# A change to a kernel

A Trainium2 kernel in Tile for eight cores. Each change is traced through the code before it is run; then its result is given, and at the end why.

## The inputs

From the reference program:

~~~python
kernel_name = 'mk_decoder_postln_d1_seqx_r4_f95a65'
~~~

The reference program's inputs, by name, type and shape, before any split over the cores:

~~~text
x: bfloat16 [4, 512, 256]
ctx_768: bfloat16 [4, 512, 192]
L0_attn_W_qkv: bfloat16 [3072, 256]
L0_attn_W_out: bfloat16 [256, 1024]
L0_attn_b_out: bfloat16 [256]
L0_xattn_w_q: bfloat16 [256, 1024]
L0_xattn_w_k: bfloat16 [192, 1024]
L0_xattn_w_v: bfloat16 [192, 1024]
L0_xattn_w_o: bfloat16 [1024, 256]
L0_xattn_b_o: bfloat16 [256]
L0_ffn_gate_w: bfloat16 [8, 256]
L0_ffn_gate_up_proj: bfloat16 [8, 256, 512]
L0_ffn_down_proj: bfloat16 [8, 256, 256]
~~~

## The kernel

This version passes the check below. Parts that the changes do not touch are left out, as marked.

~~~python
from concourse import mybir
import concourse.bass as bass
from concourse.masks import make_identity
A = mybir.AluOpType
AF = mybir.ActivationFunctionType
AX = mybir.AxisListType
f32, f16, bf = mybir.dt.float32, mybir.dt.float16, mybir.dt.bfloat16
i32 = mybir.dt.int32
Z0 = 1.3316
GAIN = 1.0 / 88
NPASS = 6
GROUPS = ((0, 8), (8, 8))
ACT_HEADS = (2, 2)
BIG = 2.0 ** 100
def input_shard_spec():
    return {
        "x": (("core_a", "core_b"), None, None),
        "ctx_768": (("core_a", "core_b"), None, None),
    }
class Buf:
    def __init__(self, ap):
        self.ap, self.writer, self.readers = ap, None, []
    def __getitem__(self, k):
        return self.ap[k]
class Plan:
    def __init__(self):
        self.ops = []
    def op(self, eng, cost, fn, r=(), w=(), lag=0.0, bias=0.0, alts=()):
        deps = set()
        for b in r:
            if b.writer is not None:
                deps.add(b.writer)
        for b in w:
            if b.writer is not None:
                deps.add(b.writer)
            deps.update(b.readers)
        i = len(self.ops)
        deps.discard(i)
        self.ops.append([[(eng, cost, fn)] + list(alts), deps, lag, bias])
        for b in w:
            b.writer, b.readers = i, []
        for b in r:
            b.readers.append(i)
        return i
    def issue(self):
        n = len(self.ops)
        succ = [[] for _ in range(n)]
        left = [0] * n
        for i, o in enumerate(self.ops):
            left[i] = len(o[1])
            for d in o[1]:
                succ[d].append(i)
        rank = [0.0] * n
        for i in range(n - 1, -1, -1):
            alts, _, lag, bias = self.ops[i]
            rank[i] = min(c for _, c, _ in alts) + 0.1 + lag + bias + max([rank[j] for j in succ[i]] or [0.0])
        hop = {"V": 0.13, "A": 0.05, "P": 0.1, "T": 0.0, "D": 0.0}
        free = {e: 0.0 for e in hop}
        done = {}
        ready = []
        for i in range(n):
            if not left[i]:
                ready.append(i)
        order = []
        def at(i, e):
            return max([done[d][0] + (hop[e] if done[d][1] == e else 0.2) for d in self.ops[i][1]] or [0.0])
        start = {}
        while len(order) < n:
            for i in ready:
                if i not in start:
                    start[i] = [(e, c, fn, at(i, e)) for e, c, fn in self.ops[i][0]]
            cand = []
            for i in ready:
                e, c, fn, a = min(start[i], key=lambda q: max(free[q[0]], q[3]) + q[1] + (1.0 if q[0] == "V" and free["V"] > 25 else 0.0))
                cand.append((max(free[e], a), i, e, c, fn, a))
            t, _, e, _, _, _ = min(cand, key=lambda q: q[0])
            t, i, e, c, fn, a = max((q for q in cand if q[2] == e and q[0] <= t), key=lambda q: rank[q[1]])
            ready.remove(i)
            order.append((t, e, c, fn))
            free[e] = t + c
            done[i] = (t + c + self.ops[i][2], e)
            for j in succ[i]:
                left[j] -= 1
                if not left[j]:
                    ready.append(j)
        self.order = [q[:3] for q in order]
        for q in order:
            q[3]()
def kernel(tc, ins, outs):
# ... lines 90 to 93 left out
    V_, S_, P_, T_ = nc.vector, nc.scalar, nc.gpsimd, nc.tensor
    with tc.sbuf_pool(name="w", bufs=1) as wp, tc.psum_pool(name="ps", bufs=1) as pp:
# ... lines 96 to 98 left out
        def W(shape, name, dt=bf):
            return wp.tile(shape, dt, name=name)
        def B(shape, name, dt=bf):
            return Buf(W(shape, name, dt))
        def parts(t, n):
            return [Buf(t[:, k]) for k in range(n)]
        class Ring:
            def __init__(self, n, shape, name, dt, pool=None):
                self.b = [Buf((pool or wp).tile(shape, dt, name=f"{name}_{k}")) for k in range(n)]
                self.k = 0
            def get(self):
                self.k += 1
                return self.b[(self.k - 1) % len(self.b)]
# ... lines 112 to 127 left out
        sel = W([8, 8, 128], "sel", f16)
        nc.gpsimd.tensor_copy(sel[:], ident16[0:8, 0:8].rearrange("p (a o) -> p a o", o=1).broadcast_to([8, 8, 128]))
        KT = W([128, 8, 512], "KT", f32); QT = W([128, 8, 256], "QT", f32)
        V = W([128, 4, 16, 65], "V", f16); KT2 = W([128, 8, 512], "KT2", f16); V2 = W([128, 4, 16, 65], "V2", f16)
        nc.gpsimd.memset(V[:, :, :, 64:65], 1.0)
        nc.gpsimd.memset(V2[:, :, :, 64:65], 1.0)
        KTb = parts(KT, 8); QTb = parts(QT, 8); KT2b = parts(KT2, 8)
        Vb = [[Buf(None) for _ in range(2)] for _ in range(4)]; V2b = [[Buf(None) for _ in range(2)] for _ in range(4)]
        rS = Ring(2, [128, 512], "pS", f32, pp)
        counts = [pp.tile([128, 8, 64], f32, name=f"cnt{k}") for k in range(2)]
        countb = [parts(c, 8) for c in counts]
        rTS = Ring(2, [128, 512], "pT", f32, pp)
        rO = Ring(1, [128, 512], "pO", f32, pp)
        rTO = Ring(1, [128, 512], "pTO", f32, pp)
        NG = len(GROUPS)
        S32 = [[B([128, 512], f"S32_{g}_{k}", f32) for k in range(GROUPS[g][1])] for g in range(NG)]
        T16 = [[B([128, 512], f"T16_{g}_{k}", f16) for k in range(GROUPS[g][1])] for g in range(NG)]
        rM = [Ring(2, [128, 512], f"M{g}", f16) for g in range(NG)]
        rMb = [Ring(2, [128, 512], f"Mb{g}", bf) for g in range(NG)]
        rY = [Ring(1, [128, 512], f"Y{g}", f32) for g in range(NG)]
        rE = [Ring(2, [128, 512], f"e{g}", f16) for g in range(NG)]
        rMK = Ring(2, [128, 512], "mk", f16)
        rJ = Ring(1, [128, 512], "junk", f16)
        rP = Ring(2, [128, 2, 512], "p", f16)
        rOb = [Ring(2, [128, 128], f"O{k}", f16) for k in range(2)]
        rE2 = Ring(3, [128, 4, 128], "ex", bf)
        sm = [{n: Ring(3, [128, GROUPS[g][1]], f"{n}{g}", f32) for n in ("c", "d", "t", "aw", "dm", "u", "pr", "fl", "gn", "nt", "sg")} for g in range(NG)]
        m8 = [W([128, GROUPS[g][1], 8], f"m8_{g}", f32) for g in range(NG)]; m8b = [parts(m8[g], GROUPS[g][1]) for g in range(NG)]
        oh = [B([128, GROUPS[g][1], 8], f"oh_{g}", f32) for g in range(NG)]
        thr = [Ring(2, [128, GROUPS[g][1]], f"thr{g}", f32) for g in range(NG)]
        chk = W([128, 96], "chk", f32)
        qi = [[Buf(chk[:, it * 16 + h0:it * 16 + h0 + n]) for h0, n in GROUPS] for it in range(2)]
        rcs = [[Buf(chk[:, 32 + w_ * 32 + it * 16:48 + w_ * 32 + it * 16]) for it in range(2)] for w_ in range(2)]
        chk_users = [b_ for l_ in qi for b_ in l_]
        isg = W([128, 2, 16], "isg", f32); isgb = [Buf(None) for _ in GROUPS]
        nbias = W([128, 2, 16], "nbias", f32); nbb = [Buf(None) for _ in GROUPS]
        yt = [B([128, 256], f"y{it}") for it in range(2)]
        ptp = tc.sbuf_pool(name="ptp", bufs=1)
        ptpool = ptp.__enter__()
        rPT = Ring(2, [128, 8, 128], "pTs", f16, ptpool)
        early = early_cm.__enter__()
        def E(shape, name, dt=bf):
            return Buf(early.tile(shape, dt, name=name))
        xT = E([128, 2, 512], "xT"); xqT = E([128, 2, 256], "xqT"); cT = E([128, 2, 512], "cT"); cTb = [Buf(None), Buf(None)]
        WT = early.tile([128, 2, 3072], bf, name="WT")
        WTb = {n: Buf(None) for n in ("k0", "q0", "k1", "q1", "v")}
# ... lines 174 to 179 left out
        def dma(cost, out, in_, w, tr=False):
            f = nc.sync.dma_start_transpose if tr else nc.sync.dma_start
            op("D", cost, lambda: f(out=out, in_=in_), w=[w], lag=1.7, bias=1000.0)
        def wt(n, a, b):
            dma(.3 + (b - a) * .00175, WT[:, :, a:b], Wqkv[a:b, :], WTb[n], True)
# ... lines 185 to 204 left out
        def mms(out, pairs):
            def go():
                for k, (l, r) in enumerate(pairs):
                    T_.matmul(out, lhsT=l, rhs=r, start=k == 0, stop=k == len(pairs) - 1)
            return go
        def copy_any(dst, src, eng, r, w, n=512):
            op("A", .05 + n * .84e-3, lambda: S_.copy(dst, src), r=r, w=w, alts=[("V", .07 + n * 1.04e-3, lambda: V_.tensor_copy(dst, src))])
        def project_qk(hg):
# ... lines 213 to 217 left out
            QH = QHb.ap[:].bitcast(f16).rearrange("p (a b) -> p a b", a=4)
# ... lines 219 to 221 left out
                def covmm():
                    for m in range(2):
                        mms(pc[:, m * 256:(m + 1) * 256], [(xn[:, t, m * 128:(m + 1) * 128], xn[:, t, :]) for t in range(4)])()
# ... lines 225 to 234 left out
                def qmm(ps=ps, b2=b2, m=m):
                    for h in range(m):
                        blk = b0 + b2 + h
                        mms(ps[:, h * 256:(h + 1) * 256], [(WT[:, k, blk * 128:(blk + 1) * 128], xqT[:, k, :]) for k in range(2)])()
# ... lines 239 to 247 left out
            def grammm(ps=ps):
                for b in range(nb):
                    mms(ps[:, b * 128:(b + 1) * 128], [(WT[:, k, 1024 + (b0 + b) * 128:1152 + (b0 + b) * 128], wcov[:, k, b * 128:(b + 1) * 128]) for k in range(2)])()
            op("T", .13 * nb, grammm, r=[wcov, kn], w=[ps])
            op("V", .07 + nb * .135, lambda ps=ps: V_.tensor_tensor(gram[:, 0:nb, :], ps[:, 0:nb * 128].rearrange("p (a b) -> p a b", a=nb), bdiag[:].rearrange("p (o b) -> p o b", o=1).broadcast_to([128, nb, 128]), A.mult), r=[ps], w=[gram])
# ... lines 253 to 255 left out
                def umm(ps=ps, b2=b2, m=m):
                    for h in range(m):
                        blk = b0 + b2 + h
                        T_.matmul(ps[:, h * 256:(h + 1) * 256], lhsT=gram[:, b2 + h, :], rhs=QH[:, b2 + h, :], start=True, stop=True)
                op("T", .115 * m, umm, r=[gram, QHb], w=[ps])
                op("V", .07 + m * .27, lambda ps=ps, b2=b2, m=m: V_.tensor_tensor(zv[:, b2:b2 + m, :], ps[:, 0:m * 256].rearrange("p (a b) -> p a b", a=m), QT[:, b0 + b2:b0 + b2 + m, :], A.mult), r=[ps] + QTb[b0 + b2:b0 + b2 + m], w=[zb])
            pk = rTO.get()
            def stat():
                for it in range(2):
                    for b in range(nb):
                        c_ = it * 8 + b * 2
                        T_.matmul(pk[:, c_:c_ + 2], lhsT=zv[:, b, it * 128:(it + 1) * 128], rhs=bones[:], start=True, stop=True)
# ... lines 268 to 270 left out
            op("V", .08, lambda: V_.tensor_scalar(vs[:], pk[:, 0:16].rearrange("p (a b) -> p a b", a=2)[:, :, 0:nh], 1e-20, None, A.max), r=[pk], w=[vs])
            op("V", .08, lambda: V_.tensor_scalar(ri[:], vs[:].bitcast(i32), 1, None, A.logical_shift_right), r=[vs], w=[ri])
            op("V", .08, lambda: V_.tensor_scalar(rj[:], ri[:], -1.0, 1597463007.0, A.mult, A.add), r=[ri], w=[rj])
            op("V", .08, lambda: V_.tensor_tensor(ry[:], rj[:].bitcast(f32), rj[:].bitcast(f32), A.mult), r=[rj], w=[ry])
            op("V", .08, lambda: V_.tensor_tensor(ry[:], ry[:], vs[:], A.mult), r=[vs], w=[ry])
            op("V", .08, lambda: V_.tensor_scalar(ry[:], ry[:], -0.5, 1.5, A.mult, A.add), w=[ry])
            op("V", .08, lambda: V_.tensor_tensor(isg[:, :, hs], ry[:], rj[:].bitcast(f32), A.mult), r=[ry, rj], w=[isgb[hg]])
            op("V", .08, lambda: V_.scalar_tensor_tensor(nbias[:, :, hs], vs[:], -Z0 / 16, isg[:, :, hs], A.mult, A.mult), r=[vs, isgb[hg]], w=[nbb[hg]])
        def project_v():
            for tk in range(4):
                for hh in range(2):
                    ps = rTS.get()
                    op("T", .45, mms(ps[:], [(xT[:, k, tk * 128:(tk + 1) * 128], WT[:, k, 2048 + hh * 512:2560 + hh * 512]) for k in range(2)]), r=[xT, WTb["v"]], w=[ps])
                    op("A", .48, lambda ps=ps, tk=tk, hh=hh: S_.activation(V[:, tk, hh * 8:(hh + 1) * 8, 0:64], ps[:].rearrange("p (a b) -> p a b", a=8), AF.Relu), r=[ps], w=[Vb[tk][hh]], alts=[("V", .6, lambda ps=ps, tk=tk, hh=hh: V_.tensor_scalar(V[:, tk, hh * 8:(hh + 1) * 8, 0:64], ps[:].rearrange("p (a b) -> p a b", a=8), 0.0, None, A.max))])
# ... lines 285 to 296 left out
            def gt():
                for k in range(2):
                    T_.transpose(pgb[:, k * 8:(k + 1) * 8], gwn[:, k * 128:(k + 1) * 128], ident[0:8, 0:8])
            op("T", .1, gt, r=[gwn], w=[pg])
            op("V", .08, lambda: V_.tensor_copy(gT[:], pgb[:, 0:16].rearrange("p (a b) -> p a b", a=2)), r=[pg], w=[gT])
        def load_late():
            def go():
                early_cm.__exit__(None, None, None)
                late_box["cm"] = tc.sbuf_pool(name="late", bufs=1, reuse_waits="tile")
                late = late_box["cm"].__enter__()
                late_box["gup"] = late.tile([128, 8, 2, 512], bf, name="gup"); late_box["dwn"] = late.tile([128, 8, 2, 256], bf, name="dwn")
                nc.sync.dma_start(out=late_box["gup"][:], in_=ins["L0_ffn_gate_up_proj"].rearrange("e (k p) q -> p e k q", p=128))
                nc.sync.dma_start(out=late_box["dwn"][:], in_=ins["L0_ffn_down_proj"].rearrange("e (k p) q -> p e k q", p=128))
            op("D", 9.5, go, r=early_users, w=early_users + [moe_w], lag=1.7)
# ... lines 311 to 316 left out
                def smm(ss=ss, blk=blk):
                    for o_ in range(2):
                        hp = slice(o_ * 64, o_ * 64 + 64)
                        T_.matmul(ss[o_][:], lhsT=QT[hp, blk, isl], rhs=KT[hp, blk, :], start=True, stop=True)
# ... lines 321 to 326 left out
                    op("P", .66, lambda T=T, S=S, sc=sc: P_.tensor_scalar(T[:], S[:], sc, -Z0, A.mult, A.add), r=[S, isgb[hg]], w=[T],
                       alts=[("A", .71, lambda T=T, S=S, sc=sc: S_.activation(T[:], S[:], AF.Identity, bias=mz[:], scale=sc)),
                             ("V", .4, lambda T=T, S=S, sc=sc: V_.tensor_scalar(T[:], S[:], sc, -Z0, A.mult, A.add))])
        thr_of = {}
        def search(it, hg):
            t = dp = g = None
            get = lambda n: sm[hg][n].get()
            def vop(fn, r, w):
                op("V", .077, fn, r=r, w=[w])
            cnt = counts[hg]
            NH = GROUPS[hg][1]
            for p in range(NPASS):
# ... lines 339 to 353 left out
                ND = NH - ACT_HEADS[hg] if 0 < p and not last else NH
# ... lines 355 to 363 left out
                for hh in range(ND):
                    M = (rMb if last else rM)[hg].get()
                    T = T16[hg][hh]
                    if p == 0:
                        op("V", .202, lambda M=M, T=T: V_.tensor_scalar(M[:], T[:], 0.0, None, A.is_ge), r=[T], w=[M])
                    elif not last:
                        op("V", .263, lambda M=M, T=T, t=t, hh=hh: V_.tensor_scalar(M[:], T[:], t[:, hh:hh + 1], None, A.is_ge), r=[T, t], w=[M])
                    else:
                        op("V", .263, lambda M=M, T=T, t=t, hh=hh: V_.tensor_scalar(M[:], T[:], t[:, hh:hh + 1], -BIG, A.is_ge, A.mult), r=[T, t], w=[M])
                    idn = ident if last else ident16
                    op("T", .29, mms(cnt[:, hh, :], [(idn[:], M[:, k * 64:(k + 1) * 64]) for k in range(8)]), r=[M], w=[countb[hg][hh]])
                    if last:
                        Y = rY[hg].get()
                        op("P", 1.11, lambda Y=Y, M=M, hh=hh: P_.tensor_tensor(Y[:], S32[hg][hh][:], M[:], A.add), r=[S32[hg][hh], M], w=[Y])
                        op("V", .602, lambda Y=Y, hh=hh: V_.max(m8[hg][:, hh, :], Y[:]), r=[Y], w=[m8b[hg][hh]])
                op("V", .075 * ND, lambda c=c, ND=ND: V_.tensor_reduce(c[:, 0:ND], cnt[:, 0:ND, :], AX.X, A.add), r=countb[hg][0:ND], w=[c])
# ... lines 380 to 405 left out
            op("V", .13, lambda: V_.tensor_tensor(o8[:], iota8[:, 0:NH, :], q[:].rearrange("p (a o) -> p a o", o=1).broadcast_to([128, NH, 8]), A.is_equal), r=[q], w=[o8])
            op("V", .13, lambda: V_.tensor_tensor(o8[:], o8[:], m8[hg][:], A.mult), r=m8b[hg], w=[o8])
            op("V", .13, lambda: V_.tensor_reduce(th[:], o8[:], AX.X, A.add), r=[o8], w=[th])
            thr_of[it, hg] = th
        def attend(it, hg):
            th = thr_of[it, hg]
            for hh in range(GROUPS[hg][1]):
# ... lines 413 to 418 left out
                    op("V", .663, lambda p=p, S=S, e=e, hh=hh: V_.scalar_tensor_tensor(p[:, hh % 2, :], S[:], th[:, hh:hh + 1], e[:], A.is_ge, A.mult), r=[S, th, e], w=[p])
                else:
                    mk = rMK.get()
                    op("V", .396, lambda mk=mk, S=S, hh=hh: V_.tensor_scalar(mk[:], S[:], th[:, hh:hh + 1], None, A.is_ge), r=[S, th], w=[mk])
                    op("P", 1.11, lambda p=p, mk=mk, e=e, hh=hh: P_.tensor_tensor(p[:, hh % 2, :], mk[:], e[:], A.mult), r=[mk, e], w=[p])
# ... lines 424 to 428 left out
                pov = po.ap[:, 0:130].rearrange("p (a b) -> p a b", a=2)
                def av(pov=pov, pT=pT, h=h):
                    for k in range(2):
                        mms(pov[:, k, :], [(pT[:, k * 4 + j, :], V[:, j, h - 1 + k, :]) for j in range(4)])()
                op("T", .32, av, r=[pT] + [Vb[j][h // 8] for j in range(4)], w=[po])
                norm_heads(it, 0, pov, po, h - 1)
        def norm_heads(it, w_, pov, po, h0):
            c0 = 32 + w_ * 32 + it * 16 + h0
            rc = Buf(None)
            chk_users.append(rc)
            rcv = chk[:, c0:c0 + 2].rearrange("p (a o) -> p a o", o=1)
            ob = rOb[w_].get()
            op("V", .08, lambda: V_.reciprocal(rcv, pov[:, :, 64:65]), r=[po], w=[rc])
            op("V", .21, lambda: V_.tensor_tensor(ob[:].rearrange("p (a b) -> p a b", a=2), pov[:, :, 0:64], rcv.broadcast_to([128, 2, 64]), A.mult), r=[po, rc], w=[ob])
            ot, otb = OTt[w_], OTb[w_]
            pt = rTS.get()
            ptv = pt.ap[:].bitcast(f16)[:, 0:128]
            op("T", .07, lambda: T_.transpose(ptv, ob[:], ident16[:]), r=[ob], w=[pt])
            dv = ot[:, h0 // 2, :]
            op("A", .16, lambda: S_.copy(dv, ptv), r=[pt], w=[otb[h0 // 2]], alts=[("V", .14, lambda: V_.tensor_copy(dv, ptv))])
        OTt = [W([128, 8, 128], f"OT{k}", f16) for k in range(2)]
        OTb = [[Buf(None) for _ in range(8)] for _ in range(2)]
        tb = {}
        def tl(shape, name, dt=f32, n=1):
            if name not in tb:
                tb[name] = Ring(n, shape, "t_" + name, dt)
            return tb[name].get()
        def transpose_cols(src, srcb, n, eng="A"):
            pt = rTS.get()
            ptv = pt.ap[:].bitcast(f16)
            def go():
                for k in range(n):
                    T_.transpose(ptv[:, k * 128:(k + 1) * 128], src[:, k * 128:(k + 1) * 128], ident16[:])
            op("T", .065 * n, go, r=srcb, w=[pt])
            dst = tl([128, n, 128], f"tc{n}", f16, 1 if n == 8 else 3)
            dv, sv = dst[:], ptv[:, 0:n * 128].rearrange("p (a b) -> p a b", a=n)
            op("A", .05 + n * .1075, lambda: S_.copy(dv, sv), r=[pt], w=[dst], alts=[("V", .07 + n * .066, lambda: V_.tensor_copy(dv, sv))])
            return dst
        def layernorm(r, o, o16=None):
            st = tl([128, 6], "st"); mv = tl([128, 2], "mv"); rs = tl([128, 1], "rs")
            op("V", .33, lambda: V_.bn_stats(st[:], r[:]), r=[r], w=[st])
            op("V", .08, lambda: V_.bn_aggr(mv[:], st[:]), r=[st], w=[mv])
            op("P", .15, lambda: P_.tensor_tensor(rs[:], mv[:, 1:2], eps[:], A.add), r=[mv], w=[rs])
            op("P", .5, lambda: P_.tensor_tensor(rs[:], rs[:], mh[:], A.pow), w=[rs])
            for d in ([o16] if o16 else []) + [o]:
                op("V", .33, lambda d=d: V_.tensor_scalar(d[:], r[:], mv[:, 0:1], rs[:], A.subtract, A.mult), r=[r, mv, rs], w=[d])
        def proj(w_, w, resid, name):
            po = rTO.get()
            ot = OTt[w_]
            op("T", 8 * .115, mms(po[:, 0:256], [(ot[:, k, :], w[:, k, :]) for k in range(8)]), r=OTb[w_] + [w], w=[po])
            r = tl([128, 256], name)
            op("V", .34, lambda: V_.tensor_tensor(r[:], po[:, 0:256], resid[:], A.add), r=[po, resid], w=[r])
            return r
        def tail(it):
            xb = tl([128, 256], "xb")
            op("P", .63, lambda: P_.tensor_tensor(xb[:], xq[:, it, :], bo1[:], A.add), r=[xq, bo1], w=[xb])
# ... lines 485 to 494 left out
                def q2mm(ps=ps, b4=b4):
                    for b in range(4):
                        blk = b4 * 4 + b
                        mms(ps[:, b * 128:(b + 1) * 128], [(wq[:, k, blk * 128:(blk + 1) * 128], x1T[:, k, :]) for k in range(2)])()
                op("T", .5, q2mm, r=[wq, x1T], w=[ps])
                copy_any(Q2[:, b4 * 4:b4 * 4 + 4, :], ps[:].rearrange("p (a b) -> p a b", a=4), "AV"[b4], [ps], [q2b[b4]])
            for h in range(16):
                hp = slice((h % 2) * 64, (h % 2) * 64 + 64)
                s = rTS.get()
                def s2(s=s, h=h, hp=hp):
                    for j in range(4):
                        T_.matmul(s[:, j * 128:(j + 1) * 128], lhsT=KT2[hp, h // 2, j * 128:(j + 1) * 128], rhs=Q2[hp, h // 2, :], start=True, stop=True)
# ... lines 507 to 527 left out
            def vop(fn, r, w):
                op("V", .077, fn, r=r, w=[w])
# ... lines 530 to 542 left out
            R = tl([128, 8, 128], "R", f16); rb = tl_parts.setdefault("R", [Buf(None), Buf(None)])
            for e4 in range(2):
                ps = rTS.get()
                def rmm(ps=ps, e4=e4):
                    for e_ in range(4):
                        T_.matmul(ps[:, e_ * 128:(e_ + 1) * 128], lhsT=sel[:, e4 * 4 + e_, :], rhs=rT[:], start=True, stop=True)
# ... lines 549 to 551 left out
            for e_ in range(8):
# ... lines 553 to 555 left out
                ps = rTS.get()
                def gu(ps=ps, e_=e_, b0=0, rhs=x2T):
                    gup = late_box["gup"]
                    for b in range(b0, b0 + 2):
                        mms(ps[:, b * 128:(b + 1) * 128], [(gup[:, e_, k, b * 128:(b + 1) * 128], rhs[:, k, :]) for k in range(2)])()
# ... lines 561 to 568 left out
                op("V", .335, lambda hg=hg, hh=hh, ps=ps: V_.tensor_tensor(hh[:], hg[:].rearrange("p (a b) -> p a b", a=2), ps[:, 256:512].rearrange("p (a b) -> p a b", a=2), A.mult), r=[hg, ps, ub], w=[hh])
                def dn(hh=hh, e_=e_):
                    for k in range(2):
                        T_.matmul(pd[:, 0:256], lhsT=hh[:, k, :], rhs=late_box["dwn"][:, e_, k, :], start=e_ == 0 and k == 0, stop=e_ == 7 and k == 1)
# ... lines 573 to 579 left out
        def widen():
            extra = []
            for g in range(NG):
                b_ = Buf(counts[g][:].rearrange("p a b -> p (a b)"))
                b_.readers = sorted({i_ for c_ in countb[g] for i_ in c_.readers + [c_.writer] if i_ is not None})
                extra.append(b_)
            wide.b = rTS.b + rS.b + extra[0:1]
            wideo.b = rTO.b + extra[1:2]
# ... lines 588 to 598 left out
        tail(0)
        for g in range(NG):
            search(1, g)
        for g in range(NG):
            attend(1, g)
        widen()
# ... lines 605 to 607 left out
        def exact():
            gup, dwn = late_box["gup"], late_box["dwn"]
            psn = [0]
            banks = [b_.ap for b_ in wide.b[0:4]] + [rO.b[0].ap, wideo.b[0].ap]
            def bank():
                psn[0] += 1
                return banks[psn[0] % 4]
            def ps_s(dt=f32, n=512):
                return bank()[:, 0:n]
            def ps_t(dt=bf, n=1024):
                return bank()[:].bitcast(dt)
            def ps_o(n=512):
                psn[0] += 1
                return banks[4 + psn[0] % 2][:, 0:n]
            def evict(dst, src):
                nc.scalar.copy(dst, src)
            class sb:
                wide_ = [b_.ap for g_ in S32 for b_ in g_]
                half_ = [b_.ap for g_ in T16 for b_ in g_]
                held, cur, col = {}, None, 512
                @classmethod
                def place(cls, n, dt):
                    if dt == f16 and n <= 512:
                        return cls.half_.pop()[:, 0:n]
                    words = n if dt == f32 else n // 2
                    if cls.col + words > 512:
                        cls.cur, cls.col = cls.wide_.pop(), 0
                    v_ = cls.cur[:, cls.col:cls.col + words]
                    cls.col += words
                    return v_ if dt == f32 else v_.bitcast(dt)
                @classmethod
                def tile(cls, shape, dt, name, tag=None, bufs=1):
                    n = 1
                    for q_ in shape[1:]:
                        n *= q_
                    if name not in cls.held:
                        cls.held[name] = [0, [cls.place(n, dt) for _ in range(2 if name == "tc2" else 1)]]
                    h_ = cls.held[name]
                    h_[0] += 1
                    v_ = h_[1][h_[0] % len(h_[1])]
                    return v_ if len(shape) == 2 else v_.rearrange("p (a b) -> p a b", a=shape[1])
            def transpose_cols(src, n):
                pt = ps_t(f16)
                for k in range(n):
                    nc.tensor.transpose(pt[:, k * 128:(k + 1) * 128], src[:, k * 128:(k + 1) * 128], ident16[:])
                dst = sb.tile([128, n, 128], f16, name=f"tc{n}", tag=f"tc{n}")
                evict(dst[:], pt[:, 0:n * 128].rearrange("p (a b) -> p a b", a=n))
                return dst
            def layernorm(r, out_dt, name):
                st = sb.tile([128, 6], f32, name="st"); mv = sb.tile([128, 2], f32, name="mv"); rs = sb.tile([128, 1], f32, name="rs")
                nc.vector.bn_stats(st[:], r[:])
                nc.vector.bn_aggr(mv[:], st[:])
                nc.gpsimd.tensor_tensor(rs[:], mv[:, 1:2], eps[:], A.add)
                nc.gpsimd.tensor_tensor(rs[:], rs[:], mh[:], A.pow)
                o = sb.tile([128, 256], out_dt, name=name)
                nc.vector.tensor_scalar(o[:], r[:], mv[:, 0:1], rs[:], A.subtract, A.mult)
                return o
            def norm_heads(O, po, h0):
                rc = sb.tile([128, 4, 1], f32, name="rc")
                nc.vector.reciprocal(rc[:], po[:, :, 64:65])
                nc.vector.tensor_tensor(O[:, h0 * 64:(h0 + 4) * 64].rearrange("p (a b) -> p a b", a=4), po[:, :, 0:64], rc[:].broadcast_to([128, 4, 64]), A.mult)
            def proj(O, w, resid):
                OT = transpose_cols(O, 8)
                po = ps_o(256)
                for k in range(8):
                    nc.tensor.matmul(po[:], lhsT=OT[:, k, :], rhs=w[:, k, :], start=k == 0, stop=k == 7)
                r = sb.tile([128, 256], f32, name="r")
                nc.vector.tensor_tensor(r[:], po[:], resid[:], A.add)
                return r
            for it in range(2):
                isl = slice(it * 128, (it + 1) * 128)
                xb = sb.tile([128, 256], f32, name="xb")
                nc.gpsimd.tensor_tensor(xb[:], xq[:, it, :], bo1[:], A.add)
                O = sb.tile([128, 1024], f16, name="O")
                for h in range(16):
                    hp = slice((h % 2) * 64, (h % 2) * 64 + 64)
                    s = ps_s()
                    nc.tensor.matmul(s[:], lhsT=QT[hp, h // 2, isl], rhs=KT[hp, h // 2, :], start=True, stop=True)
                    sf = sb.tile([128, 512], f32, name="sf")
                    sg = sb.tile([128, 512], f32, name="sg")
                    nc.scalar.copy(sf[:], s[:])
                    m8 = sb.tile([128, 7, 8], f32, name="m8")
                    cur = sf
                    for rnd in range(7):
                        nc.vector.max(m8[:, rnd, :], cur[:])
                        if rnd < 6:
                            nc.vector.match_replace(out=sg[:], in_to_replace=m8[:, rnd, :], in_values=cur[:], imm_value=-3e38)
                            cur = sg
                    nm = sb.tile([128, 1], f32, name="nm")
                    nc.vector.tensor_scalar(nm[:], m8[:, 0, 0:1], -1.0 / 16, None, A.mult)
                    e = sb.tile([128, 512], f16, name="e")
                    nc.scalar.activation(e[:], s[:], AF.Exp, bias=nm[:], scale=1.0 / 16)
                    p = sb.tile([128, 512], f16, name="p")
                    nc.vector.scalar_tensor_tensor(p[:], sf[:], m8[:, 6, 2:3], e[:], A.is_ge, A.mult)
                    pT = transpose_cols(p, 4)
                    if h % 4 == 0:
                        po = ps_o(260).rearrange("p (a b) -> p a b", a=4)
                    for j in range(4):
                        nc.tensor.matmul(po[:, h % 4, :], lhsT=pT[:, j, :], rhs=V[:, j, h, :], start=j == 0, stop=j == 3)
                    if h % 4 == 3:
                        norm_heads(O, po, h - 3)
                r1 = proj(O, WoT, xb)
                x1 = layernorm(r1, f32, "x1")
                x1b = sb.tile([128, 256], f16, name="x1b")
                nc.scalar.copy(x1b[:], x1[:])
                xr = sb.tile([128, 256], f32, name="xr")
                nc.gpsimd.tensor_tensor(xr[:], x1[:], bo2[:], A.add)
                x1T = transpose_cols(x1b, 2)
                Q2 = sb.tile([128, 8, 128], f16, name="Q2")
                for b4 in range(2):
                    ps = ps_s()
                    for b in range(4):
                        blk = b4 * 4 + b
                        for k in range(2):
                            nc.tensor.matmul(ps[:, b * 128:(b + 1) * 128], lhsT=wq[:, k, blk * 128:(blk + 1) * 128], rhs=x1T[:, k, :], start=k == 0, stop=k == 1)
                    evict(Q2[:, b4 * 4:b4 * 4 + 4, :], ps[:].rearrange("p (a b) -> p a b", a=4))
                O2 = sb.tile([128, 1024], f16, name="O2")
                for h in range(16):
                    hp = slice((h % 2) * 64, (h % 2) * 64 + 64)
                    s = ps_s()
                    nc.tensor.matmul(s[:], lhsT=Q2[hp, h // 2, :], rhs=KT2[hp, h // 2, :], start=True, stop=True)
                    nm = sb.tile([128, 1], f32, name="nm2")
                    nc.vector.tensor_reduce(nm[:], s[:], AX.X, A.max)
                    nc.vector.tensor_scalar(nm[:], nm[:], -1.0 / 8, None, A.mult)
                    e = sb.tile([128, 512], f16, name="e")
                    nc.scalar.activation(e[:], s[:], AF.Exp, bias=nm[:], scale=1.0 / 8)
                    pT = transpose_cols(e, 4)
                    if h % 4 == 0:
                        po = ps_o(260).rearrange("p (a b) -> p a b", a=4)
                    for j in range(4):
                        nc.tensor.matmul(po[:, h % 4, :], lhsT=pT[:, j, :], rhs=V2[:, j, h, :], start=j == 0, stop=j == 3)
                    if h % 4 == 3:
                        norm_heads(O2, po, h - 3)
                r2 = proj(O2, wo, xr)
                x2 = layernorm(r2, f32, "x2")
                x2b = sb.tile([128, 256], f16, name="x2b")
                nc.scalar.copy(x2b[:], x2[:])
                x2l = sb.tile([128, 256], f16, name="x2l")
                nc.gpsimd.tensor_tensor(x2l[:], x2[:], x2b[:], A.subtract)
                x2T = transpose_cols(x2b, 2)
                x2lT = transpose_cols(x2l, 2)
                pl = ps_o(8)
                for k in range(2):
                    nc.tensor.matmul(pl[:], lhsT=x2T[:, k, :], rhs=gT[:, k, :], start=k == 0, stop=False)
                for k in range(2):
                    nc.tensor.matmul(pl[:], lhsT=x2lT[:, k, :], rhs=gT[:, k, :], start=False, stop=k == 1)
                lg = sb.tile([128, 8], f32, name="lg"); t8 = sb.tile([128, 8], f32, name="t8")
                nc.vector.tensor_copy(lg[:], pl[:])
                nc.vector.max(t8[:], lg[:])
                nm = sb.tile([128, 1], f32, name="nm3")
                nc.vector.tensor_scalar(nm[:], t8[:, 0:1], -1.0, None, A.mult)
                pe = sb.tile([128, 8], f32, name="pe"); z = sb.tile([128, 1], f32, name="z")
                nc.scalar.activation(pe[:], lg[:], AF.Exp, bias=nm[:], accum_out=z[:])
                nc.vector.reciprocal(z[:], z[:])
                nc.vector.tensor_scalar(pe[:], pe[:], z[:], None, A.mult)
                rt = sb.tile([128, 8], f32, name="rt"); den = sb.tile([128, 1], f32, name="den")
                nc.vector.scalar_tensor_tensor(rt[:], lg[:], t8[:, 1:2], pe[:], A.is_ge, A.mult)
                for _ in range(2):
                    nc.vector.tensor_reduce(den[:], rt[:], AX.X, A.add)
                    nc.vector.tensor_scalar(den[:], den[:], 1e-9, None, A.add)
                    nc.vector.reciprocal(den[:], den[:])
                    nc.vector.tensor_scalar(rt[:], rt[:], den[:], None, A.mult)
                nc.vector.tensor_scalar(rt[:], rt[:], 0.5, None, A.mult)
                acc = x2
                for e_ in range(8):
                    ps = ps_s()
                    for b in range(4):
                        for k in range(2):
                            nc.tensor.matmul(ps[:, b * 128:(b + 1) * 128], lhsT=gup[:, e_, k, b * 128:(b + 1) * 128], rhs=x2T[:, k, :], start=k == 0, stop=k == 1)
                    th = sb.tile([128, 256], f32, name="th")
                    nc.scalar.activation(th[:], ps[:, 0:256], AF.Tanh, scale=0.5)
                    hg = sb.tile([128, 256], f32, name="hg")
                    nc.vector.scalar_tensor_tensor(hg[:], th[:], 1.0, ps[:, 0:256], A.add, A.mult)
                    hh = sb.tile([128, 2, 128], f16, name="hh")
                    nc.vector.tensor_tensor(hh[:], hg[:].rearrange("p (a b) -> p a b", a=2), ps[:, 256:512].rearrange("p (a b) -> p a b", a=2), A.mult)
                    pd = ps_o(256)
                    for k in range(2):
                        nc.tensor.matmul(pd[:], lhsT=hh[:, k, :], rhs=dwn[:, e_, k, :], start=k == 0, stop=k == 1)
                    nacc = sb.tile([128, 256], f32, name="acc")
                    nc.vector.scalar_tensor_tensor(nacc[:], pd[:], rt[:, e_:e_ + 1], acc[:], A.mult, A.add)
                    acc = nacc
                y = layernorm(acc, bf, "y")
                nc.vector.tensor_copy(yt[it][:], y[:])
        ok = W([128, 96], "ok", f32); okb = Buf(None); flag = B([1, 2], "flag", i32); fsum = B([1, 1], "fsum", f32)
        for c0, lo, hi in ((0, -0.5, 7.5), (32, 2.0 ** -15, 0.125), (64, 1e-30, 1e30)):
            op("V", .1, lambda c0=c0, lo=lo: V_.tensor_scalar(ok[:, c0:c0 + 32], chk[:, c0:c0 + 32], lo, None, A.is_ge), r=chk_users, w=[okb])
            op("V", .1, lambda c0=c0, hi=hi: V_.scalar_tensor_tensor(ok[:, c0:c0 + 32], chk[:, c0:c0 + 32], hi, ok[:, c0:c0 + 32], A.is_le, A.mult), r=chk_users, w=[okb])
        pf = rO.get()
        op("T", .2, lambda: T_.matmul(pf[0:1, 0:96], lhsT=onesf[:, 0:1], rhs=ok[:], start=True, stop=True), r=[okb], w=[pf])
        op("V", .2, lambda: V_.tensor_reduce(fsum[:], pf[0:1, 0:96], AX.X, A.add), r=[pf], w=[fsum])
        op("V", .1, lambda: V_.tensor_scalar(flag[:, 0:1], fsum[:], 128 * 96 - 0.5, None, A.is_lt), r=[fsum], w=[flag])
        with tc.manual_schedule():
            pl.issue()
        bad = nc.values_load(flag[0:1, 0:1], min_val=0, max_val=1)
        with tc.If(bad > 0):
            exact()
        late_box["cm"].__exit__(None, None, None)
        ptp.__exit__(None, None, None)
        with tc.sbuf_pool(name="ev", bufs=1) as evp:
            every = evp.tile([128, 2, 8, 256], bf, name="every")
            with tc.collective(replica_groups=[list(range(8))], shared_outs=[every[:]], sems=1) as cc:
                (recv,) = cc.sems
                for it in range(2):
                    cc.remote_dma_broadcast_einops(every[:, it], yt[it][:], remote_sem=recv, repeat="R p f -> S p R f")
                cc.wait_inc(recv, 32, acquire=[every[:]])
            for it in range(2):
                nc.sync.dma_start(out=outs[0].rearrange("b n d -> (b n) d").rearrange("(r t p) f -> t p r f", t=2, p=128)[it], in_=every[:, it])
~~~

## The check

Each version is built for the chip and then run in the instruction-level simulator with its race detector on. The run must end, and the outputs must be finite and agree with the reference within bounds. A version can fail by a data race, a semaphore race, a deadlock, NaN or inf, wrong values, a read of memory that it has not written, or a refusal by the build. The simulator fills memory that was never written with NaN and refuses most reads of bytes that still belong to an earlier tile. Tile gives a tile its slot at its first write; tiles of one tag take their slots in the order in which the code first writes them, while other ready work may be reordered; a deadlock over slots is found when the kernel is built.

## Change 1, to the kernel above

~~~diff
--- before.py
+++ after.py
@@ -140,7 +140,11 @@
         rO = Ring(1, [128, 512], "pO", f32, pp)
         rTO = Ring(1, [128, 512], "pTO", f32, pp)
         NG = len(GROUPS)
-        S32 = [[B([128, 512], f"S32_{g}_{k}", f32) for k in range(GROUPS[g][1])] for g in range(NG)]
+        S32 = [[B([128, 512], f"S32_{g}_{k}", f32) for k in range(GROUPS[g][1])] if g == 0 else [None] * 4 + [B([128, 512], f"S32_{g}_{k}", f32) for k in range(4, GROUPS[g][1])] for g in range(NG)]
+        ebig = W([128, 2048], "ebig", f32)
+        for k in range(4):
+            S32[NG - 1][k] = Buf(ebig[:, k * 512:(k + 1) * 512])
+        every = ebig[:].bitcast(bf).rearrange("p (t r f) -> p t r f", t=2, r=8)
         T16 = [[B([128, 512], f"T16_{g}_{k}", f16) for k in range(GROUPS[g][1])] for g in range(NG)]
         rM = [Ring(2, [128, 512], f"M{g}", f16) for g in range(NG)]
         rMb = [Ring(2, [128, 512], f"Mb{g}", bf) for g in range(NG)]
@@ -622,7 +626,7 @@
             def evict(dst, src):
                 nc.scalar.copy(dst, src)
             class sb:
-                wide_ = [b_.ap for g_ in S32 for b_ in g_]
+                wide_ = [b_.ap for b_ in S32[0]] + [b_.ap for b_ in S32[1][4:]]
                 half_ = [b_.ap for g_ in T16 for b_ in g_]
                 held, cur, col = {}, None, 512
                 @classmethod
@@ -662,10 +666,10 @@
                 o = sb.tile([128, 256], out_dt, name=name)
                 nc.vector.tensor_scalar(o[:], r[:], mv[:, 0:1], rs[:], A.subtract, A.mult)
                 return o
-            def norm_heads(O, po, h0):
-                rc = sb.tile([128, 4, 1], f32, name="rc")
+            def norm_heads(O, po, b_):
+                rc = sb.tile([128, 2, 1], f32, name="rc")
                 nc.vector.reciprocal(rc[:], po[:, :, 64:65])
-                nc.vector.tensor_tensor(O[:, h0 * 64:(h0 + 4) * 64].rearrange("p (a b) -> p a b", a=4), po[:, :, 0:64], rc[:].broadcast_to([128, 4, 64]), A.mult)
+                nc.vector.tensor_tensor(O[:, bass.ds(b_ * 128, 128)].rearrange("p (a b) -> p a b", a=2), po[:, :, 0:64], rc[:].broadcast_to([128, 2, 64]), A.mult)
             def proj(O, w, resid):
                 OT = transpose_cols(O, 8)
                 po = ps_o(256)
@@ -679,33 +683,32 @@
                 xb = sb.tile([128, 256], f32, name="xb")
                 nc.gpsimd.tensor_tensor(xb[:], xq[:, it, :], bo1[:], A.add)
                 O = sb.tile([128, 1024], f16, name="O")
-                for h in range(16):
-                    hp = slice((h % 2) * 64, (h % 2) * 64 + 64)
-                    s = ps_s()
-                    nc.tensor.matmul(s[:], lhsT=QT[hp, h // 2, isl], rhs=KT[hp, h // 2, :], start=True, stop=True)
-                    sf = sb.tile([128, 512], f32, name="sf")
-                    sg = sb.tile([128, 512], f32, name="sg")
-                    nc.scalar.copy(sf[:], s[:])
-                    m8 = sb.tile([128, 7, 8], f32, name="m8")
-                    cur = sf
-                    for rnd in range(7):
-                        nc.vector.max(m8[:, rnd, :], cur[:])
-                        if rnd < 6:
-                            nc.vector.match_replace(out=sg[:], in_to_replace=m8[:, rnd, :], in_values=cur[:], imm_value=-3e38)
-                            cur = sg
-                    nm = sb.tile([128, 1], f32, name="nm")
-                    nc.vector.tensor_scalar(nm[:], m8[:, 0, 0:1], -1.0 / 16, None, A.mult)
-                    e = sb.tile([128, 512], f16, name="e")
-                    nc.scalar.activation(e[:], s[:], AF.Exp, bias=nm[:], scale=1.0 / 16)
-                    p = sb.tile([128, 512], f16, name="p")
-                    nc.vector.scalar_tensor_tensor(p[:], sf[:], m8[:, 6, 2:3], e[:], A.is_ge, A.mult)
-                    pT = transpose_cols(p, 4)
-                    if h % 4 == 0:
-                        po = ps_o(260).rearrange("p (a b) -> p a b", a=4)
-                    for j in range(4):
-                        nc.tensor.matmul(po[:, h % 4, :], lhsT=pT[:, j, :], rhs=V[:, j, h, :], start=j == 0, stop=j == 3)
-                    if h % 4 == 3:
-                        norm_heads(O, po, h - 3)
+                with tc.For_i(0, 8, 1) as b_:
+                    po = ps_o(130).rearrange("p (a b) -> p a b", a=2)
+                    for o_ in range(2):
+                        hp = slice(o_ * 64, o_ * 64 + 64)
+                        s = ps_s()
+                        nc.tensor.matmul(s[:], lhsT=QT[hp, bass.ds(b_, 1), isl].rearrange("p o n -> p (o n)"), rhs=KT[hp, bass.ds(b_, 1), :].rearrange("p o n -> p (o n)"), start=True, stop=True)
+                        sf = sb.tile([128, 512], f32, name="sf")
+                        sg = sb.tile([128, 512], f32, name="sg")
+                        nc.scalar.copy(sf[:], s[:])
+                        m8 = sb.tile([128, 7, 8], f32, name="m8")
+                        cur = sf
+                        for rnd in range(7):
+                            nc.vector.max(m8[:, rnd, :], cur[:])
+                            if rnd < 6:
+                                nc.vector.match_replace(out=sg[:], in_to_replace=m8[:, rnd, :], in_values=cur[:], imm_value=-3e38)
+                                cur = sg
+                        nm = sb.tile([128, 1], f32, name="nm")
+                        nc.vector.tensor_scalar(nm[:], m8[:, 0, 0:1], -1.0 / 16, None, A.mult)
+                        e = sb.tile([128, 512], f16, name="e")
+                        nc.scalar.activation(e[:], sf[:], AF.Exp, bias=nm[:], scale=1.0 / 16)
+                        p = sb.tile([128, 512], f16, name="p")
+                        nc.vector.scalar_tensor_tensor(p[:], sf[:], m8[:, 6, 2:3], e[:], A.is_ge, A.mult)
+                        pT = transpose_cols(p, 4)
+                        for j in range(4):
+                            nc.tensor.matmul(po[:, o_, :], lhsT=pT[:, j, :], rhs=V[:, j, bass.ds(b_ * 2 + o_, 1), :].rearrange("p o n -> p (o n)"), start=j == 0, stop=j == 3)
+                    norm_heads(O, po, b_)
                 r1 = proj(O, WoT, xb)
                 x1 = layernorm(r1, f32, "x1")
                 x1b = sb.tile([128, 256], f16, name="x1b")
@@ -722,22 +725,21 @@
                             nc.tensor.matmul(ps[:, b * 128:(b + 1) * 128], lhsT=wq[:, k, blk * 128:(blk + 1) * 128], rhs=x1T[:, k, :], start=k == 0, stop=k == 1)
                     evict(Q2[:, b4 * 4:b4 * 4 + 4, :], ps[:].rearrange("p (a b) -> p a b", a=4))
                 O2 = sb.tile([128, 1024], f16, name="O2")
-                for h in range(16):
-                    hp = slice((h % 2) * 64, (h % 2) * 64 + 64)
-                    s = ps_s()
-                    nc.tensor.matmul(s[:], lhsT=Q2[hp, h // 2, :], rhs=KT2[hp, h // 2, :], start=True, stop=True)
-                    nm = sb.tile([128, 1], f32, name="nm2")
-                    nc.vector.tensor_reduce(nm[:], s[:], AX.X, A.max)
-                    nc.vector.tensor_scalar(nm[:], nm[:], -1.0 / 8, None, A.mult)
-                    e = sb.tile([128, 512], f16, name="e")
-                    nc.scalar.activation(e[:], s[:], AF.Exp, bias=nm[:], scale=1.0 / 8)
-                    pT = transpose_cols(e, 4)
-                    if h % 4 == 0:
-                        po = ps_o(260).rearrange("p (a b) -> p a b", a=4)
-                    for j in range(4):
-                        nc.tensor.matmul(po[:, h % 4, :], lhsT=pT[:, j, :], rhs=V2[:, j, h, :], start=j == 0, stop=j == 3)
-                    if h % 4 == 3:
-                        norm_heads(O2, po, h - 3)
+                with tc.For_i(0, 8, 1) as b_:
+                    po = ps_o(130).rearrange("p (a b) -> p a b", a=2)
+                    for o_ in range(2):
+                        hp = slice(o_ * 64, o_ * 64 + 64)
+                        s = ps_s()
+                        nc.tensor.matmul(s[:], lhsT=Q2[hp, bass.ds(b_, 1), :].rearrange("p o n -> p (o n)"), rhs=KT2[hp, bass.ds(b_, 1), :].rearrange("p o n -> p (o n)"), start=True, stop=True)
+                        nm = sb.tile([128, 1], f32, name="nm2")
+                        nc.vector.tensor_reduce(nm[:], s[:], AX.X, A.max)
+                        nc.vector.tensor_scalar(nm[:], nm[:], -1.0 / 8, None, A.mult)
+                        e = sb.tile([128, 512], f16, name="e")
+                        nc.scalar.activation(e[:], s[:], AF.Exp, bias=nm[:], scale=1.0 / 8)
+                        pT = transpose_cols(e, 4)
+                        for j in range(4):
+                            nc.tensor.matmul(po[:, o_, :], lhsT=pT[:, j, :], rhs=V2[:, j, bass.ds(b_ * 2 + o_, 1), :].rearrange("p o n -> p (o n)"), start=j == 0, stop=j == 3)
+                    norm_heads(O2, po, b_)
                 r2 = proj(O2, wo, xr)
                 x2 = layernorm(r2, f32, "x2")
                 x2b = sb.tile([128, 256], f16, name="x2b")
@@ -768,12 +770,14 @@
                     nc.vector.reciprocal(den[:], den[:])
                     nc.vector.tensor_scalar(rt[:], rt[:], den[:], None, A.mult)
                 nc.vector.tensor_scalar(rt[:], rt[:], 0.5, None, A.mult)
-                acc = x2
-                for e_ in range(8):
+                acc = sb.tile([128, 256], f32, name="acc")
+                nc.vector.tensor_copy(acc[:], x2[:])
+                with tc.For_i(0, 8, 1) as e_:
                     ps = ps_s()
+                    gu_, dw_ = gup[:, bass.ds(e_, 1), :, :].rearrange("p o k n -> p (o k) n"), dwn[:, bass.ds(e_, 1), :, :].rearrange("p o k n -> p (o k) n")
                     for b in range(4):
                         for k in range(2):
-                            nc.tensor.matmul(ps[:, b * 128:(b + 1) * 128], lhsT=gup[:, e_, k, b * 128:(b + 1) * 128], rhs=x2T[:, k, :], start=k == 0, stop=k == 1)
+                            nc.tensor.matmul(ps[:, b * 128:(b + 1) * 128], lhsT=gu_[:, k, b * 128:(b + 1) * 128], rhs=x2T[:, k, :], start=k == 0, stop=k == 1)
                     th = sb.tile([128, 256], f32, name="th")
                     nc.scalar.activation(th[:], ps[:, 0:256], AF.Tanh, scale=0.5)
                     hg = sb.tile([128, 256], f32, name="hg")
@@ -782,10 +786,8 @@
                     nc.vector.tensor_tensor(hh[:], hg[:].rearrange("p (a b) -> p a b", a=2), ps[:, 256:512].rearrange("p (a b) -> p a b", a=2), A.mult)
                     pd = ps_o(256)
                     for k in range(2):
-                        nc.tensor.matmul(pd[:], lhsT=hh[:, k, :], rhs=dwn[:, e_, k, :], start=k == 0, stop=k == 1)
-                    nacc = sb.tile([128, 256], f32, name="acc")
-                    nc.vector.scalar_tensor_tensor(nacc[:], pd[:], rt[:, e_:e_ + 1], acc[:], A.mult, A.add)
-                    acc = nacc
+                        nc.tensor.matmul(pd[:], lhsT=hh[:, k, :], rhs=dw_[:, k, :], start=k == 0, stop=k == 1)
+                    nc.vector.scalar_tensor_tensor(acc[:], pd[:], rt[:, bass.ds(e_, 1)], acc[:], A.mult, A.add)
                 y = layernorm(acc, bf, "y")
                 nc.vector.tensor_copy(yt[it][:], y[:])
         ok = W([128, 96], "ok", f32); okb = Buf(None); flag = B([1, 2], "flag", i32); fsum = B([1, 1], "fsum", f32)
@@ -796,19 +798,26 @@
         op("T", .2, lambda: T_.matmul(pf[0:1, 0:96], lhsT=onesf[:, 0:1], rhs=ok[:], start=True, stop=True), r=[okb], w=[pf])
         op("V", .2, lambda: V_.tensor_reduce(fsum[:], pf[0:1, 0:96], AX.X, A.add), r=[pf], w=[fsum])
         op("V", .1, lambda: V_.tensor_scalar(flag[:, 0:1], fsum[:], 128 * 96 - 0.5, None, A.is_lt), r=[fsum], w=[flag])
+        cc_box = {}
+        evb = Buf(None)
+        op("V", .1, lambda: V_.tensor_copy(every[:, 0, 0, 0:8], OTt[0][:, :, 0]), r=OTb[0], w=S32[NG - 1][0:4] + [evb])
+        op("V", .1, lambda: V_.tensor_copy(every[:, 1, 0, 0:8], OTt[0][:, :, 0]), r=OTb[0], w=[evb])
+        def open_cc():
+            cm = tc.collective(replica_groups=[list(range(8))], shared_outs=[every], sems=1)
+            cc_box["cm"], cc_box["cc"] = cm, cm.__enter__()
+        op("P", 1.0, open_cc, r=[evb])
         with tc.manual_schedule():
             pl.issue()
         bad = nc.values_load(flag[0:1, 0:1], min_val=0, max_val=1)
         with tc.If(bad > 0):
             exact()
+        cc = cc_box["cc"]
+        (recv,) = cc.sems
+        for it in range(2):
+            cc.remote_dma_broadcast_einops(every[:, it], yt[it][:], remote_sem=recv, repeat="R p f -> S p R f")
+        cc.wait_inc(recv, 32, acquire=[every])
+        cc_box["cm"].__exit__(None, None, None)
+        for it in range(2):
+            nc.sync.dma_start(out=outs[0].rearrange("b n d -> (b n) d").rearrange("(r t p) f -> t p r f", t=2, p=128)[it], in_=every[:, it])
         late_box["cm"].__exit__(None, None, None)
         ptp.__exit__(None, None, None)
-        with tc.sbuf_pool(name="ev", bufs=1) as evp:
-            every = evp.tile([128, 2, 8, 256], bf, name="every")
-            with tc.collective(replica_groups=[list(range(8))], shared_outs=[every[:]], sems=1) as cc:
-                (recv,) = cc.sems
-                for it in range(2):
-                    cc.remote_dma_broadcast_einops(every[:, it], yt[it][:], remote_sem=recv, repeat="R p f -> S p R f")
-                cc.wait_inc(recv, 32, acquire=[every[:]])
-            for it in range(2):
-                nc.sync.dma_start(out=outs[0].rearrange("b n d -> (b n) d").rearrange("(r t p) f -> t p r f", t=2, p=128)[it], in_=every[:, it])
~~~

### Trace

1. The hunks in order.
 - S32 group 1, slots 0..3, become 512-word views of a new `ebig` [128, 2048] f32. `every` is a bf16 view of the same bytes.
 - `sb.wide_` in `exact` drops those four views.
 - `norm_heads` takes a pair index and handles two heads.
 - The first attention becomes `tc.For_i(0, 8, 1)` with two heads per trip, and Exp reads `sf` instead of `s`.
 - The second attention gets the same loop form.
 - `acc` is now placed before the expert loop and updated in place. The expert loop is a `For_i` with `gup`/`dwn` views through `bass.ds(e_, 1)`.
 - Two copies into `every` and an `open_cc` op join the plan.
 - The broadcast, wait and output DMAs now precede the pool exits, and the "ev" pool is gone.

2. Shapes of the first hunk. `GROUPS = ((0, 8), (8, 8))`, so NG is 2 and each group has 8 heads. For g == 1 the list is `[None] * 4` plus B tiles for k = 4..7, eight entries. The loop fills 0..3 with columns 0:512, 512:1024, 1024:1536, 1536:2048. `ebig` is 8192 bytes per partition, as bf16 4096 elements, and 2*8*256 = 4096. The rearrange fits. The four removed tiles held 4*2048 = 8192 bytes, so the pool "w" does not grow.

3. Do the S32 users still work? Indexing a `Buf` goes to `self.ap[k]`, here an AP instead of a tile, with the same [128, 512] f32 shape. `P_.tensor_tensor(Y[:], S32[hg][hh][:], ...)` sees the same operand. Writers of S32 in left-out lines of the score step reach these buffers under the same list name. No fault follows.

4. Is `every` free when `open_cc` runs? The copy op has `w=S32[NG - 1][0:4] + [evb]`, so `Plan.op` adds the last writers and all readers of the four buffers as dependencies. The op is appended after `attend(1, 1)`, the last printed plan user of them. The second copy writes `evb`, so it depends on the first. `open_cc` has `r=[evb]` and follows the second. `every[:, 0, 0, 0:8]` and `OTt[0][:, :, 0]` are both [128, 8], f16 to bf16, on VectorE in SBUF, which is legal. Between that point and the broadcast, only `exact` could touch the four views, and its list omits them. This closes on the new `wide_` line.

5. Omitting them shortens the scratch supply. `S32[0]` gives 8 and `S32[1][4:]` gives 4, so `wide_` holds 12 blocks of 512 words instead of 16. Is 12 enough? `place` opens a block with `cls.cur, cls.col = cls.wide_.pop(), 0` whenever `cls.col + words > 512`, never returns to an older block, and never frees. f16 requests of at most 512 elements go to `half_`. The column starts at 512. The placements of trip it = 0 follow in code order.
 - `xb` 256 words: block 1, column 256.
 - `O` 1024 f16 = 512 words: 256 + 512 > 512, block 2, column 512.
 - `sf` 512: block 3. `sg` 512: block 4.
 - `m8` 56: block 5, column 56. `nm`: 57. `e`, `p`, `tc4` go to `half_`. `rc` is now 2 words: 59.
 - `tc8` 1024 f16 = 512 words: block 6, column 512.
 - `r` 256: block 7, column 256. `st` 262, `mv` 264, `rs` 265.
 - `x1` 256: 265 + 256 = 521, block 8, column 256. `x1b` goes to `half_`. `xr` 256: exactly 512, stays in block 8. `tc2` takes two halves.
 - `Q2` 512 words: block 9. `O2` 512 words: block 10, column 512.
 - `nm2` 1: block 11, column 1. `e`, `tc4`, `rc`, `tc8`, `r`, `st`, `mv`, `rs` are already held.
 - `x2` 256: column 257. `x2b`, `x2l` go to `half_`.
 - `lg` 265, `t8` 273, `nm3` 274, `pe` 282, `z` 283, `rt` 291, `den` 292.
 - `acc` 256: 548 > 512, block 12, column 256.
 - `th` 256: exactly 512, still block 12.
 - `hg` 256: 768 > 512, a pop for block 13.

6. Block 13 does not exist. `wide_` is empty after 12 pops, so `cls.wide_.pop()` raises an IndexError while the kernel is being traced. `exact()` is called unconditionally in Python inside `with tc.If(bad > 0)`, so the runtime value of `flag` does not protect the build. The `For_i` bodies are traced once, which does not lessen the count, since names are cached in `held` either way.

7. Cross-check against the passing code. There `rc` is 4 words, which shifts block 5 only from 59 to 61. `th` opens block 12 and `hg` fills it, `acc` opens block 13 and `y` (128 words) joins it. That is 13 of 16, consistent with a pass. The changed version needs 13 as well, with `hg` and `y` in the last one, but owns 12.

8. Could `half_` absorb any of it? Its use is e, p, tc4, x1b, two tc2, x2b, x2l, hh: 9 of 16. `place` tests `dt == f16 and n <= 512`, and `hg` is f32, so its spare blocks are never considered.

9. The loops. `bass.ds(b_, 1)` selects a block 0..7, and V takes `b_ * 2 + o_`, 0..15. `O[:, bass.ds(b_ * 128, 128)]` covers 0..1023. Partitions stay static through `hp`. `po` uses 130 of 512 columns, heads 0 and 1 in sequence, each group finished before the next starts. That the second `start=True` clears bits of the same bank does no harm: the Trainium skill's page on PSUM says only bits are cleared and finished data stays. `acc` is initialised by `tensor_copy` before the loop reads it.

10. PSUM rotation: `ps_s` and `ps_t` pick banks when the body is traced, so every trip reuses the same ones. `po` comes from the last two banks and the scores from the first four, so the live sum is not overwritten. Exp reads `sf`, written by `nc.scalar.copy` from the same scores.

11. The tail: `yt[it]` is written by the plan or by `exact`, then broadcast. `wait_inc(recv, 32, acquire=[every])` precedes the output DMAs, as two broadcasts did before. Whether an open collective may span an `If` with loops is something the Trainium skill does not say, and the verdict does not need it.

12. Ranking. The exhausted scratch list is certain, independent of schedule and data, and met while the program is being constructed, before any simulation. The values and ordering examined elsewhere hold. The forecast is that the build stops for lack of scratch space in `exact`, when `hg` is placed.

Verdict before the run: the build refuses it (chance of passing: 3 in 100).

### Result

The version was refused by the build.

~~~text
AssertionError: a register-held lhsT / LDWEIGHTS address is not supported with float32 operands
~~~

## Trying a fix

The message concerns a matmul whose stationary operand is float32 and has an address held in a register. `QT` is placed as `f32`, and the change turned the static `QT[hp, h // 2, isl]` into `lhsT=QT[hp, bass.ds(b_, 1), isl]` with `b_` from `tc.For_i`. The other looped `lhsT` operands are `Q2` (f16) and `gup` (bf16). A repair must give float32 weights a fixed address: VectorE copies the pair's block into `qf` once per trip, and both heads read it. Unrolling would undo the loop. The refusal comes early in `exact`, before the shortage of steps 5 and 6: 12 blocks owned, 13 needed. `place` abandons partly filled blocks, so it must place first-fit. With `qf` of 128 words that takes 11 blocks.

~~~diff
--- before.py
+++ after.py
@@ -629,5 +629,5 @@
                 wide_ = [b_.ap for b_ in S32[0]] + [b_.ap for b_ in S32[1][4:]]
                 half_ = [b_.ap for g_ in T16 for b_ in g_]
-                held, cur, col = {}, None, 512
+                held, open_ = {}, []
                 @classmethod
                 def place(cls, n, dt):
@@ -635,8 +635,10 @@
                         return cls.half_.pop()[:, 0:n]
                     words = n if dt == f32 else n // 2
-                    if cls.col + words > 512:
-                        cls.cur, cls.col = cls.wide_.pop(), 0
-                    v_ = cls.cur[:, cls.col:cls.col + words]
-                    cls.col += words
+                    blk_ = next((q_ for q_ in cls.open_ if q_[1] + words <= 512), None)
+                    if blk_ is None:
+                        blk_ = [cls.wide_.pop(), 0]
+                        cls.open_.append(blk_)
+                    v_ = blk_[0][:, blk_[1]:blk_[1] + words]
+                    blk_[1] += words
                     return v_ if dt == f32 else v_.bitcast(dt)
                 @classmethod
@@ -684,10 +686,12 @@
                 nc.gpsimd.tensor_tensor(xb[:], xq[:, it, :], bo1[:], A.add)
                 O = sb.tile([128, 1024], f16, name="O")
+                qf = sb.tile([128, 128], f32, name="qf")
                 with tc.For_i(0, 8, 1) as b_:
+                    nc.vector.tensor_copy(qf[:], QT[:, bass.ds(b_, 1), isl].rearrange("p o n -> p (o n)"))
                     po = ps_o(130).rearrange("p (a b) -> p a b", a=2)
                     for o_ in range(2):
                         hp = slice(o_ * 64, o_ * 64 + 64)
                         s = ps_s()
-                        nc.tensor.matmul(s[:], lhsT=QT[hp, bass.ds(b_, 1), isl].rearrange("p o n -> p (o n)"), rhs=KT[hp, bass.ds(b_, 1), :].rearrange("p o n -> p (o n)"), start=True, stop=True)
+                        nc.tensor.matmul(s[:], lhsT=qf[hp, :], rhs=KT[hp, bass.ds(b_, 1), :].rearrange("p o n -> p (o n)"), start=True, stop=True)
                         sf = sb.tile([128, 512], f32, name="sf")
                         sg = sb.tile([128, 512], f32, name="sg")
~~~

`qf` has a fixed address and keeps the partitions of both heads, so the float32 weights meet the rule with unchanged values. First-fit fills six blocks with the 512-word items and five with the rest: 11 of 12. The moving operand `KT` stays float32 at a register address, which the message does not name. The open collective around the `If` with loops is the main remaining risk, since the refused build stopped inside it. Chance of passing: 62 in 100.

The patched version was refused by the build.

~~~text
AssertionError: matmul with a register-addressed operand needs every operand at partition 0; lhsT starts at partition 64
~~~

### A second try, on top of the first

The first refusal is gone: `lhsT` now has a fixed address. The patch fell short, because `KT` stayed the register-addressed operand. The message wants every operand of such a matmul at partition 0, and its 64 is the start of `qf[hp, :]` at `o_` = 1, where `hp` is 64 to 128. The change's `bass.ds(b_, 1)` brings this about; with static indices the same partitions passed. The second attention has the same slip in `Q2[hp, ...]` and `KT2[hp, ...]`. Both loops need fixed addresses for both score operands, copied once per trip over all 128 partitions: `kf`, `q2f` and `k2f` join `qf`. The matmuls on `V`, `V2`, `gup` and `dwn` start at partition 0 and need nothing.

~~~diff
--- before.py
+++ after.py
@@ -689,9 +689,11 @@
                 with tc.For_i(0, 8, 1) as b_:
                     nc.vector.tensor_copy(qf[:], QT[:, bass.ds(b_, 1), isl].rearrange("p o n -> p (o n)"))
+                    kf = sb.tile([128, 512], f32, name="kf")
+                    nc.vector.tensor_copy(kf[:], KT[:, bass.ds(b_, 1), :].rearrange("p o n -> p (o n)"))
                     po = ps_o(130).rearrange("p (a b) -> p a b", a=2)
                     for o_ in range(2):
                         hp = slice(o_ * 64, o_ * 64 + 64)
                         s = ps_s()
-                        nc.tensor.matmul(s[:], lhsT=qf[hp, :], rhs=KT[hp, bass.ds(b_, 1), :].rearrange("p o n -> p (o n)"), start=True, stop=True)
+                        nc.tensor.matmul(s[:], lhsT=qf[hp, :], rhs=kf[hp, :], start=True, stop=True)
                         sf = sb.tile([128, 512], f32, name="sf")
                         sg = sb.tile([128, 512], f32, name="sg")
@@ -730,10 +732,14 @@
                     evict(Q2[:, b4 * 4:b4 * 4 + 4, :], ps[:].rearrange("p (a b) -> p a b", a=4))
                 O2 = sb.tile([128, 1024], f16, name="O2")
+                q2f = sb.tile([128, 128], f16, name="q2f")
+                k2f = sb.tile([128, 512], f16, name="k2f")
                 with tc.For_i(0, 8, 1) as b_:
+                    nc.vector.tensor_copy(q2f[:], Q2[:, bass.ds(b_, 1), :].rearrange("p o n -> p (o n)"))
+                    nc.vector.tensor_copy(k2f[:], KT2[:, bass.ds(b_, 1), :].rearrange("p o n -> p (o n)"))
                     po = ps_o(130).rearrange("p (a b) -> p a b", a=2)
                     for o_ in range(2):
                         hp = slice(o_ * 64, o_ * 64 + 64)
                         s = ps_s()
-                        nc.tensor.matmul(s[:], lhsT=Q2[hp, bass.ds(b_, 1), :].rearrange("p o n -> p (o n)"), rhs=KT2[hp, bass.ds(b_, 1), :].rearrange("p o n -> p (o n)"), start=True, stop=True)
+                        nc.tensor.matmul(s[:], lhsT=q2f[hp, :], rhs=k2f[hp, :], start=True, stop=True)
                         nm = sb.tile([128, 1], f32, name="nm2")
                         nc.vector.tensor_reduce(nm[:], s[:], AX.X, A.max)
~~~

With both score operands at fixed addresses, the matmuls at partition 64 have the form that passed before, and every matmul still register-addressed starts at partition 0. `kf` takes a whole block, so first-fit now uses 12 of 12, with no spare. `q2f` and `k2f` raise the f16 tiles from 9 to 11 of 16. What remains unknown is the collective held open across the `If` and its loops, along with the register-addressed scalar `rt`. Chance of passing: 62 in 100.

The patched version passed the check.

The pass confirms that both refusals are gone and that `exact` finds its scratch space, with 12 blocks of 12 in use. It does not show that the arm under `bad > 0` ran, and the version was not run on a chip. The patch cures the fault for the check and keeps all three loops. It costs two copies per trip in each of the two attention loops, and the spare block. First-fit placement was not tested alone.

## Why change 1 failed

Two build rules decide the case, and both come from the messages. Float32 weights need an address fixed at build time. A matmul with any register-held operand address needs all its operands to start at the first partition. Before the change, `h` was a Python number, so every score matmul had fixed addresses and neither rule applied. In the patched version the register offsets of the score blocks sit on the inputs of copies.

On a chip. The build refuses this version, so no program exists and nothing reaches a chip.

The trace in hindsight. The forecast reached the outcome by a wrong cause. Step 9 went over the loop indices but never set the float32 type of `QT` against the register-held `lhsT`. It noted "Partitions stay static through `hp`", and did not ask whether an upper-half start is allowed beside a register-held address; the second message shows that it is not.

Step 12 is false where it says that "the build stops for lack of scratch space in `exact`, when `hg` is placed". The score matmul comes earlier in the code and is refused. For the same reason the IndexError that step 6 says is raised during tracing is never met.

The counts in steps 5 to 8 recount correctly: 12 wide blocks, 13 needed, 9 of 16 half blocks. That exhaustion is a further fault, later in the code. It was mended before any run could reach it, so no message shows it.

Step 3 leaned on left-out score lines. Step 11's doubt about a collective left open across an `If` with loops is settled for this check: the patched version keeps that form and passes.

To carry over. When an unrolled Python loop becomes `tc.For_i`, check each matmul that now depends on the loop register twice: the dtype of its `lhsT` where that address is the register-held one, since float32 is refused there while bf16 `gu_` passed, and the start partition of every operand, since a start at 64 is refused while any of them is register-addressed.
